# A change to a kernel

A Trainium2 kernel in raw Bass. Each change is traced through the code before it is run; then its result is given, and at the end why.

## The inputs

From the reference program:

~~~python
kernel_name = 'mk_macaron_d2_jaxref_r8_6e0142'
~~~

The reference program's inputs, by name, type and shape:

~~~text
L0_attn_x: float32 [8, 256, 128]
L0_attn_ln_gamma: float32 [128]
L0_attn_ln_beta: float32 [128]
L0_attn_w_qkv: float32 [128, 3072]
L0_attn_w_out: float32 [1024, 128]
L0_attn_b_out: float32 [128]
L0_ffn_ew: float32 [6, 3]
L0_ffn_act_w: float32 [6]
L0_ffn_We: float32 [20, 128, 128]
L0_ffn_be: float32 [20, 128]
L0_ffn_Wq: float32 [6, 128, 128]
L0_ffn_Wk: float32 [6, 128, 128]
L0_ffn_Wv: float32 [6, 128, 128]
L0_ffn_Wo: float32 [6, 128, 128]
L0_ffn_ln_g: float32 [128]
L0_ffn_ln_b: float32 [128]
L1_attn_in_proj_w: float32 [512, 128]
L1_attn_conv1d_w: float32 [256, 1, 4]
L1_attn_conv1d_bias: float32 [256]
L1_attn_x_proj_w: float32 [96, 256]
L1_attn_dt_proj_w: float32 [256, 64]
L1_attn_dt_proj_b: float32 [256]
L1_attn_A_log: float32 [256, 16]
L1_attn_D: float32 [256]
L1_attn_conv1db_w: float32 [256, 1, 4]
L1_attn_conv1db_bias: float32 [256]
L1_attn_x_projb_w: float32 [96, 256]
L1_attn_dt_projb_w: float32 [256, 64]
L1_attn_dt_projb_b: float32 [256]
L1_attn_A_b_log: float32 [256, 16]
L1_attn_D_b: float32 [256]
L1_attn_out_proj_w: float32 [128, 256]
L1_attn_fft_conv_w: float32 [512, 512, 5]
L1_attn_fft_conv_b: float32 [512]
L1_ffn_gate_w: float32 [128, 8]
L1_ffn_w1: float32 [8, 128, 64]
L1_ffn_w2: float32 [8, 64, 128]
L1_ffn_w3: float32 [8, 128, 64]
~~~

## The kernel

This version passes the check below. Parts that the changes do not touch are left out, as marked.

~~~python
from contextlib import ExitStack
import numpy as np
import concourse.bass as bass
from concourse import mybir
F32 = mybir.dt.float32
ALU = mybir.AluOpType
ACT = mybir.ActivationFunctionType
AX = mybir.AxisListType
P = 128
D = 128
B, N = 8, 256
TOK = B * N
TT = TOK // P
NODES = 6
HEADS, DH = 8, 16
SLOT = 32
GROUP = P // SLOT
NG = HEADS // GROUP
# ... lines 19 to 21 left out
def node_sources(c):
    nsrc = min(c + 1, 5)
    first = c - nsrc
    edge = sum(min(i + 1, 5) for i in range(c))
    return (c, first + 1, first + nsrc // 2 + 1), (edge + nsrc - 1, edge, edge + nsrc // 2)
class Kernel:
    def __init__(self, nc, d, ctx):
        self.nc, self.d, self.ctx, self.sems = nc, d, ctx, {}
        self.x = self.sb("x", [P, TT, D])
        self.xT = self.sb("xT", [P, TOK])
        self.ident = self.sb("ident", [P, P])
        self.eps = self.sb("eps", [P, 1])
        self.eps6 = self.sb("eps6", [P, 1])
    def sb(self, name, shape, ctx=None, dt=F32):
        return (ctx or self.ctx).enter_context(self.nc.sbuf_tensor(f"sb_{name}", shape, dt))
    def psum(self, name, shape, ctx, dt=F32):
        return ctx.enter_context(self.nc.psum_tensor(f"ps_{name}", shape, dt))
# ... lines 39 to 42 left out
        if id(ctx) not in self.sems:
# ... lines 44 to 47 left out
def load_phase(k, gb):
    nc = k.nc
    with ExitStack() as ctx:
        loaded = k.sem("loaded", ctx)
# ... lines 52 to 62 left out
def norm_phase(k, tag, times=1, affine=None):
    nc = k.nc
    with ExitStack() as ctx:
# ... lines 66 to 70 left out
        tp = k.psum(f"{tag}_tp", [P, 4, 512], ctx)
# ... lines 72 to 122 left out
class FfnWeights:
    def __init__(self, k, ctx):
        self.wq = k.sb("ffn_wq", [P, NODES, D], ctx)
        self.wk = k.sb("ffn_wk", [P, NODES, D], ctx)
        self.wv = k.sb("ffn_wv", [P, NODES, D], ctx)
        self.we = k.sb("ffn_we", [P, NODES, D], ctx)
        self.wo = k.sb("ffn_wo", [P, NODES, D], ctx)
        self.bq = k.sb("ffn_bq", [P, NODES], ctx)
        self.bk = k.sb("ffn_bk", [P, NODES], ctx)
        self.bo = k.sb("ffn_bo", [P, NODES], ctx)
        self.identb = k.sb("ffn_identb", [P, P], ctx, BF16)
        self.hot = k.sb("ffn_hot", [P, HEADS], ctx)
def ffn_prepare(k, w):
    nc, d = k.nc, k.d
    with ExitStack() as ctx:
# ... lines 138 to 140 left out
        wv = k.sb("prep_wv", [P, NODES, D], ctx)
        wo = k.sb("prep_wo", [P, NODES, D], ctx)
# ... lines 143 to 151 left out
        loaded = k.sem("prep_loaded", ctx)
# ... lines 153 to 204 left out
class Item:
    def __init__(self, c, b, parity):
        self.c, self.b, self.parity = c, b, parity
        self.n = b + B * c
# ... lines 209 to 214 left out
        for back in range(STAGES):
# ... lines 216 to 224 left out
    for late in range(1, STAGES):
        step(*[None] * late, *[Item(NODES - 1, B - 1 - i, (1 + i) % 2) for i in range(STAGES - late)])
def ffn_phase(k, w, tag):
    nc, d = k.nc, k.d
    with ExitStack() as ctx:
# ... lines 230 to 232 left out
        stack = k.sb(f"{tag}_stack", [P, 2, 2, HEADS, N], ctx, BF16)
# ... lines 234 to 236 left out
        mx = k.sb(f"{tag}_mx", [P, 2, HEADS], ctx)
        mr = k.sb(f"{tag}_mr", [P, 2, HEADS], ctx)
        mp = k.sb(f"{tag}_mp", [P, 2, 3, HEADS], ctx, BF16)
        pt = k.sb(f"{tag}_pt", [P, 2, NG, 2, GROUP, N], ctx)
        cs = k.sb(f"{tag}_cs", [P, NG, N], ctx)
        rsum = k.sb(f"{tag}_rsum", [P, NG, 2, GROUP], ctx)
# ... lines 243 to 262 left out
            def step(f, a, m, t):
                if not f:
                    return
                out = scr[f.parity]
                here = 16 * (f.n + 1)
                sp.wait_ge(s["p3_sb"], here)
                sp.dma_start(out.rearrange("t p n -> p t n"), parts[:, f.parity, :, :]).then_inc(s["scr_in"], 16)
                for g in range(NG):
                    if f.later(2):
                        sp.wait_ge(s["st_ps"], 4 * f.n - 6 + 2 * g)
                    if g == 0:
                        sp.wait_ge(s["scr_in"], here)
                    row = 0
                    for n in RUNS:
                        src = bass.AP(out.tensor, g * GROUP * N,
                                      [[HEADS * N, n * DH], [(6 - n) * P * N, 2], [N, GROUP], [1, N]])
                        sp.dma_start(stack[row:row + n * DH, f.parity, :, g * GROUP:(g + 1) * GROUP, :], src)\
                            .then_inc(s[f"stack{g}"], 16)
                        row += n * DH
            ffn_schedule(sp, step)
        @block.tensor
        def _(pe):
            def scores(a, j):
                g, half, pair = j // 4, j // 2 % 2, j % 2
                if j % 4 == 0:
                    pe.wait_ge(s[f"stack{g}"], 16 * len(RUNS) * (a.n + 1))
                if a.later(1) or j >= 2:
                    pe.wait_ge(s["mx_sb"], a.n * 8 + (j - 1))
                if a.later(1) and j == 0:
                    pe.wait_ge(s["mc_sb"], a.n)
                for h in range(2):
                    last = nc.tensor.matmul(s_bank[j % 2][:, h, :],
                                            stack[0:ROWS, a.parity, 0, g * GROUP + pair * 2 + h, half * P:(half + 1) * P],
                                            stack[0:ROWS, a.parity, 1, g * GROUP + pair * 2 + h, :], start=True, stop=True)
                last.then_inc(s["s_ps"], 1)
            def scores_t(m, i):
                g, half = divmod(i, 2)
# ... lines 300 to 305 left out
            def context(t, g):
                pe.wait_ge(s["pt_sb"], t.n * 4 + 2 * g + 2)
                for half in range(2):
                    for h in range(GROUP):
                        last = nc.tensor.matmul(act_bank[h * SLOT:(h + 1) * SLOT, g * N:(g + 1) * N],
                                                v[:, t.parity, half, g * GROUP + h, :],
                                                pt[:, t.parity, g, half, h, :], start=half == 0, stop=half == 1,
                                                tile_position=(0, h * SLOT))
                last.then_inc(s["ctx_ps"], 1)
# ... lines 315 to 332 left out
            def step(f, a, m, t):
# ... lines 334 to 354 left out
                if t:
                    if m:
                        pe.wait_ge(s["v_sb"], m.n + 1)
# ... lines 358 to 395 left out
        def _(dve):
# ... lines 397 to 404 left out
            def step(f, a, m, t):
                if m:
                    dve.wait_ge(s["mx_sb"], m.n * 8 + 8)
                    nc.vector.tensor_scalar(mp[:, :, 0, :], mx[:, :, :], -1.0, None, ALU.mult).then_inc(s["m1_sb"], 1)
# ... lines 409 to 414 left out
                    nc.vector.tensor_tensor(mp[:, :, 2, :], mr[:, :, :], mp[:, :, 1, :], ALU.subtract).then_inc(s["mp_sb"], 1)
                if f:
                    first_rest(f)
                if m:
                    dve.wait_ge(s["mc_sb"], m.n + 1)
                    nc.vector.tensor_copy(stack[ROWS:ROWS + MAXROWS, m.parity, 0, :, :],
                                          mrow[ROWS:ROWS + MAXROWS, :].rearrange("p (o n) -> p o n", o=1)
                                          .broadcast_to([MAXROWS, HEADS, N])).then_inc(s["m_sb"], 1)
# ... lines 423 to 425 left out
                if t:
                    dve.wait_ge(s["ct_ps"], t.n + 1)
                    ct = mix_bank[:, :].rearrange("p (g a h e) -> p g a h e", g=NG, a=2, h=GROUP)
                    nc.vector.reciprocal(rsum[:, :, :, :], ct[:, :, :, :, SUMROW]).then_inc(s["rsum_sb"], 1)
# ... lines 430 to 436 left out
                for j in range(8):
                    if a:
                        g, half, pair = j // 4, j // 2 % 2, j % 2
                        dve.wait_ge(s["s_ps"], a.n * 8 + j + 1)
                        head = g * GROUP + pair * 2
                        nc.vector.tensor_reduce(mx[:, half, head:head + 2], s_bank[j % 2][:, :, :], AX.X, ALU.max)\
                            .then_inc(s["mx_sb"], 1)
                    if t and j == 5:
                        dve.wait_ge(s["out_ps"], t.n + 1)
                        nc.vector.tensor_scalar(slice_of(nodes[t.c + 1], t), mix_bank[:, 0:N], w.bo[:, t.c:t.c + 1], None,
                                                ALU.add).then_inc(s["node_sb"], 1)
            nc.vector.memset(stack[ROWS:P, :, :, :, :], 0.0).then_inc(s["rows_set"], 1)
# ... lines 449 to 455 left out
        def _(pool):
            def step(f, a, m, t):
                if m:
                    if m.later(2):
                        pool.wait_ge(s["v_ps"], m.n - 1)
                    wait_inputs(pool, m)
                    nc.gpsimd.tensor_copy(vsrc[:, m.parity, :], slice_of(nodes[node_sources(m.c)[0][2]], m))\
                        .then_inc(s["vsrc_sb"], 1)
                if f:
                    pool.wait_ge(s["p2_sb"], f.n + 1)
                    nc.gpsimd.tensor_tensor(parts[:, f.parity, 2:4, :], r1[:, :, :], parts[:, f.parity, 1:5:3, :], ALU.subtract)\
                        .then_inc(s["p3_sb"], 16)
# ... lines 468 to 472 left out
        def _(act):
            def step(f, a, m, t):
                if m:
                    act.wait_ge(s["v_ps"], m.n + 1)
                    nc.scalar.activation(v[:, m.parity, :, :, 0:DH],
                                         act_bank[:, 0:N].rearrange("p (a h e) -> p a h e", a=2, h=HEADS),
                                         ACT.Copy).then_inc(s["v_sb"], 1)
                if f:
# ... lines 481 to 483 left out
                    for i, bias in enumerate((w.bq, w.bk)):
                        last = nc.scalar.activation(parts[:, f.parity, 5 * i, :], mix_bank[:, i * N:(i + 1) * N], ACT.Identity,
                                                    bias=bias[:, f.c:f.c + 1])
# ... lines 487 to 498 left out
                for i in range(4):
                    if m:
                        g, half = divmod(i, 2)
                        act.wait_ge(s["st_ps"], m.n * 4 + i + 1)
                        nc.scalar.activation(pt[:, m.parity, g, half, :, :], t_bank[i % 2][:, :, :], ACT.Exp)\
                            .then_inc(s["pt_sb"], 1)
                    if t and i == 1:
                        act.wait_ge(s["cb_ps"], t.n + 1)
                        nc.scalar.activation(cf[:, :], act_bank[:, 0:N], ACT.Copy).then_inc(s["cf_sb"], 1)
# ... lines 508 to 511 left out
def ffn_end(k, tag, node, banks):
    nc = k.nc
    with ExitStack() as ctx:
# ... lines 515 to 520 left out
        loaded = k.sem(f"{tag}_gb_loaded", ctx)
# ... lines 522 to 527 left out
        def _(sp):
            sp.dma_start(gb[:, :, :], k.d["ln_gb"].partition_broadcast(P)).then_inc(loaded, 16)
# ... lines 530 to 539 left out
        def _(act):
            for g in range(TT // 4):
                act.wait_ge(tok_ps, g + 1)
                flat = banks[g // 2][:, :, :].rearrange("p a n -> p (a n)")
                nc.scalar.activation(y[:, 4 * g:4 * g + 4, :].rearrange("p t d -> p (t d)"),
                                     flat[:, (g % 2) * 512:(g % 2 + 1) * 512], ACT.Copy).then_inc(tok_sb, 1)
            act.wait_ge(step_done, 2 * TT)
            nc.scalar.activation(sd[:, :], mv[:, :, 1], ACT.Sqrt, bias=k.eps6[:, :]).then_inc(sd_done, 1)
        @block.vector
        def _(dve):
# ... lines 550 to 558 left out
                nc.vector.bn_aggr(mv[:, t, :], stats[:, t, :]).then_inc(step_done, 1)
            dve.wait_ge(loaded, 16)
            chained(nc.vector.tensor_scalar(gb[:, :, :], gb[:, :, :], 0.5, None, ALU.mult), 2 * TT + 1)
            chained(nc.vector.tensor_tensor(y[:, :, :], y[:, :, :], mv[:, :, 0:1].broadcast_to([P, TT, D]), ALU.subtract),
                    2 * TT + 2)
            dve.wait_ge(sd_done, 1)
            chained(nc.vector.reciprocal(rs[:, :], sd[:, :]), 2 * TT + 3)
            chained(nc.vector.tensor_tensor(y[:, :, :], y[:, :, :],
                                            rs[:, :].rearrange("p (t o) -> p t o", o=1).broadcast_to([P, TT, D]), ALU.mult),
                    2 * TT + 4)
            chained(nc.vector.tensor_tensor(y[:, :, :], y[:, :, :], gb[:, 0:1, :].broadcast_to([P, TT, D]), ALU.mult),
                    2 * TT + 5)
            chained(nc.vector.tensor_tensor(y[:, :, :], y[:, :, :], gb[:, 1:2, :].broadcast_to([P, TT, D]), ALU.add),
# ... lines 572 to 629 stand in the diff
                sp.dma_start(t[tuple([slice(None)] * len(t.shape))], d[n]).then_inc(s["loaded"], 16)
# ... lines 631 to 777 stand in the diff
    EH = EXPERTS * HID
    CH = EH // P
    with ExitStack() as ctx:
        wg = k.sb(f"{tag}_wg", [P, EXPERTS], ctx)
        w1 = k.sb(f"{tag}_w1", [P, EH], ctx)
        w3 = k.sb(f"{tag}_w3", [P, EH], ctx)
        w2 = k.sb(f"{tag}_w2", [P, CH, D], ctx)
        lg = k.sb(f"{tag}_lg", [P, TT, EXPERTS], ctx)
        mx = k.sb(f"{tag}_mx", [P, TT], ctx)
        tot = k.sb(f"{tag}_tot", [P, TT], ctx)
        best = k.sb(f"{tag}_best", [P, TT, 8], ctx)
        rest = k.sb(f"{tag}_rest", [P, TT, EXPERTS], ctx)
        gate = k.sb(f"{tag}_gate", [P, TT, EXPERTS], ctx)
        xb = k.sb(f"{tag}_xb", [P, 2, P], ctx)
# ... lines 792 to 795 left out
        a1 = [k.psum(f"{tag}_a1{i}", [P, EH], ctx) for i in range(2)]
        a3 = [k.psum(f"{tag}_a3{i}", [P, EH], ctx) for i in range(2)]
        tp = [k.psum(f"{tag}_tp{i}", [P, CH, P], ctx) for i in range(2)]
# ... lines 799 to 813 left out
        def _(sp):
            for t, n in loads:
                sp.dma_start(t[tuple([slice(None)] * len(t.shape))], d[n]).then_inc(s["loaded"], 16)
        @block.tensor
        def _(pe):
            pe.wait_ge(s["loaded"], 16 * len(loads))
# ... lines 820 to 823 left out
            def up(t, p):
                pe.wait_ge(s["xb_sb"], t + 1)
# ... lines 826 to 828 left out
                nc.tensor.matmul(a3[p][:, :], xb[:, p, :], w3[:, :], start=True, stop=True).then_inc(s["a_ps"], 1)
            def turn(t, p):
                pe.wait_ge(s["h_sb"], t + 1)
                for c in range(CH):
                    last = nc.tensor.transpose(tp[p][:, c, :], h[:, p, c * P:(c + 1) * P], k.ident[:, :])
                last.then_inc(s["tp_ps"], 1)
            def down(t, p):
                pe.wait_ge(s["hT_sb"], t + 1)
                if later(t, 1):
                    pe.wait_ge(s["x_sb"], t - 1)
# ... lines 839 to 841 left out
            def two(pair):
# ... lines 843 to 858 left out
        def _(pool):
            def fetch(t, p):
                if later(t, 1):
                    pool.wait_ge(s["a_ps"], t - 1)
                nc.gpsimd.tensor_copy(xb[:, p, :], k.xT[:, bass.ds(t * P, P)] if not isinstance(t, int)
                                      else k.xT[:, t * P:(t + 1) * P]).then_inc(s["xb_sb"], 1)
            def multiply(t, p):
                pool.wait_ge(s["g_sb"], t + 1)
                if later(t, 1):
                    pool.wait_ge(s["tp_ps"], t - 1)
                nc.gpsimd.tensor_tensor(h[:, p, :], u1[:, p, :], u3[:, p, :], ALU.mult).then_inc(s["h_sb"], 1)
            def two(pair):
# ... lines 871 to 882 left out
        def _(act):
            act.wait_ge(s["chain"], 2)
            nc.scalar.activation(lg[:, :, :], lg[:, :, :], ACT.Exp).then_inc(s["exp_sb"], 1)
            def step(t, p):
                act.wait_ge(s["u_sb"], t + 1)
                nc.scalar.activation(u1[:, p, :], u1[:, p, :], ACT.Silu).then_inc(s["g_sb"], 1)
                act.wait_ge(s["tp_ps"], t + 1)
                nc.scalar.activation(hT[:, p, :, :], tp[p][:, :, :], ACT.Copy).then_inc(s["hT_sb"], 1)
            schedule(act, step)
        @block.vector
        def _(dve):
# ... lines 894 to 916 left out
            def finish(t, p):
                dve.wait_ge(s["y_ps"], t + 1)
                xs = k.x[:, bass.ds(t, 1), :] if not isinstance(t, int) else k.x[:, t:t + 1, :]
                yv = yp[p][:, 0:D].rearrange("p (o d) -> p o d", o=1)
                nc.vector.scalar_tensor_tensor(xs, yv, 0.5, xs, ALU.mult, ALU.add).then_inc(s["x_sb"], 1)
            def scale(t, p):
# ... lines 923 to 931 left out
            def two(pair):
# ... lines 933 to 950 left out
class Seq:
    def __init__(self, b, parity):
        self.b, self.parity = b, parity
# ... lines 954 to 963 left out
def mamba_phase(k):
    nc, d = k.nc, k.d
    with ExitStack() as ctx:
# ... lines 967 to 982 left out
        xb = k.sb("mb_xb", [P, 2, N], ctx)
# ... lines 984 to 1039 left out
        def _(pe):
            def project(f, slot):
# ... lines 1042 to 1073 left out
            def frequency(m, slot):
                seen = m.b * FREQ
                def turn(n, bank, fn):
                    since(pe, "f_sb", seen + max(n - 1, 0))
                    fn(f_bank[bank]).then_inc(s["f_ps"], 1)
# ... lines 1079 to 1156 left out
            def project_out(o, f, m):
                pe.wait_ge(s["yt_sb"], o.b + 1)
                if f:
                    pe.wait_ge(s["sz_sb"], f.b + 1)
                elif m:
                    pe.wait_ge(s["u_sb"], 2 * m.b + 2)
                else:
                    pe.wait_ge(s["x_sb"], o.b)
                for half in range(2):
                    for c in range(DC):
                        last = nc.tensor.matmul(w_bank[:, 0, half * P:(half + 1) * P], yf[:, c, half * P:(half + 1) * P],
                                                wop[:, c, :], start=c == 0, stop=c == DC - 1)
                last.then_inc(s["o_ps"], 1)
            def step(f, m, o):
                for slot in range(8):
                    if m:
                        spread(m, slot)
                        frequency(m, slot)
                    if o and slot == 0:
                        total(o, UNITS - 1)
                    if m and slot:
                        total(m, slot - 1)
                    if f:
                        project(f, slot)
                    if o and slot == OUT_SLOT:
                        project_out(o, f, m)
# ... lines 1183 to 1187 left out
        def _(act):
# ... lines 1189 to 1223 left out
            def decay(m, un, chunks=range(DC)):
# ... lines 1225 to 1228 left out
                for c in chunks:
                    for i in range(SG):
                        n = g * SG + i
                        last = nc.scalar.activation(da[:, un % 2, c, i, 1:N], dl[:, m.parity, r, c, 1:N], ACT.Exp,
                                                    scale=an[:, r, c, n:n + 1])
# ... lines 1234 to 1267 left out
            def step(f, m, o):
# ... lines 1269 to 1275 left out
                for slot in range(8):
# ... lines 1277 to 1282 left out
                    if o and slot == 1:
                        act.wait_ge(s["mv_sb"], DC * (o.b + 1))
                        nc.scalar.activation(sd[:, :], mv[:, :, 1], ACT.Sqrt, bias=k.eps[:, :]).then_inc(s["sd_sb"], 1)
# ... lines 1286 to 1289 left out
            act.wait_ge(s["loaded"], 16 * len(loads))
            nc.scalar.activation(an[:, :, :, :], an[:, :, :, :], ACT.Exp).then_inc(s["an_exp"], 1)
            act.wait_ge(s["consts"], 1)
            act.wait_ge(s["zeroed"], 3)
            mamba_schedule(act, step)
        @block.vector
        def _(dve):
            def front(f, slot):
# ... lines 1298 to 1314 left out
                elif slot in (3, 5):
# ... lines 1316 to 1320 left out
                    nc.vector.tensor_tensor(bcr[:, :], w_bank[:, 0, :], bc[:, f.parity, r, :], ALU.subtract).then_inc(s["bcr_sb"], 1)
# ... lines 1322 to 1370 left out
            def energy(o):
                dve.wait_ge(s["f_sb"], FREQ * (o.b + 1))
                nc.vector.tensor_tensor(vv[:, :, :], sq[:, :, 0:N], sq[:, :, N:2 * N], ALU.add).then_inc(s["sq2_sb"], 1)
            def gather(o):
                n = o.b + 1
                nc.vector.tensor_reduce(zo[:, :], sz[:, o.parity, :, :], AX.X, ALU.max).then_inc(s["zmax"], 1)
                dve.wait_ge(s["zmax"], 2 * n - 1)
                nc.vector.tensor_scalar(nzo[:, :], zo[:, :], -1.0, None, ALU.mult).then_inc(s["zmax"], 1)
# ... lines 1379 to 1381 left out
                dve.wait_ge(s["v_sb"], n)
# ... lines 1383 to 1390 left out
                nc.vector.tensor_tensor(yf[:, :, :], yf[:, :, :], yr[:, :, ::-1], ALU.add).then_inc(s["ysum_sb"], 1)
                dve.wait_ge(s["ysum_sb"], n)
                dve.wait_ge(s["st_sb"], DC * n)
                nc.vector.tensor_tensor(yf[:, :, :], yf[:, :, :], sz[:, o.parity, :, :], ALU.mult).then_inc(s["ym_sb"], 1)
                for c in range(DC):
                    nc.vector.bn_aggr(mv[:, c, :], st[:, c, :]).then_inc(s["mv_sb"], 1)
            def combine(o):
                n = o.b + 1
                dve.wait_ge(s["sd_sb"], n)
                nc.vector.reciprocal(rs[:, :], sd[:, :]).then_inc(s["rs_sb"], 1)
# ... lines 1401 to 1407 left out
                nc.vector.tensor_tensor(yf[:, :, :], yf[:, :, :], vv[:, :, :], ALU.add).then_inc(s["yt_sb"], 1)
            def add_output(o):
                dve.wait_ge(s["o_ps"], o.b + 1)
                xs = k.x[:, bass.ds(o.b * 2, 2), :] if not isinstance(o.b, int) else k.x[:, 2 * o.b:2 * o.b + 2, :]
                nc.vector.tensor_tensor(xs, xs, w_bank[:, 0, :].rearrange("p (t e) -> p t e", t=2), ALU.add)\
                    .then_inc(s["x_sb"], 1)
            def step(f, m, o):
                if o:
                    energy(o)
                for slot in range(8):
                    if m:
                        scan(m, slot)
                        if slot == SU:
                            collect(m, 0)
                    if o:
                        if slot == 0:
                            gather(o)
                        elif slot == 1:
                            combine(o)
                        elif slot == OUT_SLOT:
                            add_output(o)
                    if f:
                        front(f, slot)
            nc.vector.memset(da[:, :, :, :, 0:1], 0.0).then_inc(s["zeroed"], 1)
            nc.vector.memset(xp[:, :, :, 0:TAPS - 1], 0.0).then_inc(s["zeroed"], 1)
            nc.vector.memset(fc[:, :, :], 0.0).then_inc(s["zeroed"], 1)
            dve.wait_ge(s["an_exp"], 1)
            nc.vector.tensor_scalar(an[:, :, :, :], an[:, :, :, :], -1.0, None, ALU.mult).then_inc(s["consts"], 1)
# ... lines 1436 to 1439 left out
        def _(pool):
            def step(f, m, o):
                if f:
                    if positive(f.b - 1):
                        pool.wait_ge(s["z_ps"], f.b - 1)
                        pool.wait_ge(s["f_ps"], (f.b - 2) * FREQ + 1)
                    xs = k.xT[:, bass.ds(f.b * N, N)] if not isinstance(f.b, int) else k.xT[:, f.b * N:(f.b + 1) * N]
                    nc.gpsimd.tensor_copy(xb[:, f.parity, :], xs).then_inc(s["xb_sb"], 1)
                if m:
                    for un in range(UNITS):
                        n = m.b * UNITS + un + 1
                        hb = h[:, un % 2, :, :, :]
                        pool.wait_ge(s["hc_sb"], n)
                        nc.gpsimd.tensor_tensor(hb[:, :, 0:2, :], hb[:, :, 0:2, :], hb[:, :, 2:4, :], ALU.add)\
                            .then_inc(s["half_sb"], 1)
                        pool.wait_ge(s["half_sb"], n)
                        nc.gpsimd.tensor_tensor(hb[:, :, 0, :], hb[:, :, 0, :], hb[:, :, 1, :], ALU.add).then_inc(s["hs_sb"], 1)
# ... lines 1457 to 1467 left out
def program(nc, d, phases=PHASES):
    with ExitStack() as ctx:
# ... lines 1470 to 1474 left out
        for n, phase in enumerate(phases):
# ... lines 1476 to 1484 left out
            elif phase == "attn":
                attn_phase(k)
            elif phase.startswith("moe"):
                moe_phase(k, f"m{n}")
            else:
                mamba_phase(k)
        store_phase(k)
        weights.close()
def layout(i):
    f = np.float32
    a = {n: np.asarray(v) for n, v in i.items()}
    x = a["L0_attn_x"].reshape(TT, P, D).transpose(1, 0, 2)
    edges = np.array([node_sources(c)[1] for c in range(NODES)])
    we = a["L0_ffn_We"][edges]
# ... lines 1499 to 1510 stand in the diff
    inverse = np.concatenate([np.concatenate([cos2, sin2], 1), np.concatenate([-sin2, cos2], 1)]) / N
    m = {n: a["L1_attn_" + n] for n in ("conv1d_w", "conv1db_w", "conv1d_bias", "conv1db_bias", "x_proj_w", "x_projb_w", "dt_proj_w",
                                        "dt_projb_w", "dt_proj_b", "dt_projb_b", "A_log", "A_b_log", "D", "D_b", "fft_conv_w")}
    def both(forward, backward):
        v = np.stack([m[forward], m[backward]])
        return v.reshape(2, DC, P, *v.shape[2:]).transpose(2, 0, 1, *range(3, v.ndim + 1))
    xpw = np.zeros((P, 2, DC, 2, P), f)
    for r, n in enumerate(("x_proj_w", "x_projb_w")):
        wt = m[n].T.reshape(DC, P, DT_RANK + 2 * STATE).transpose(1, 0, 2)
        for i in range(3):
            xpw[:, r, :, 0, i * 2 * STATE:(i + 1) * 2 * STATE] = wt[:, :, DT_RANK:]
        xpw[:, r, :, 1, :DT_RANK] = wt[:, :, :DT_RANK]
    dtw = np.zeros((P, 2, CH_I), f)
    dtw[:DT_RANK] = np.stack([m["dt_proj_w"].T, m["dt_projb_w"].T], 1)
    w13 = {n: a[f"L1_ffn_{n}"].transpose(1, 0, 2).reshape(D, EXPERTS * HID) for n in ("w1", "w3")}
    return {
        "x": x,
        "ident": np.eye(P, dtype=f),
        "weT": we.transpose(3, 1, 0, 2),
        "weq": we[:, 0].transpose(1, 0, 2),
        "wq": by_dim(a["L0_ffn_Wq"]),
        "wk": by_dim(a["L0_ffn_Wk"]),
        "wv": a["L0_ffn_Wv"].transpose(1, 0, 2),
        "wo": a["L0_ffn_Wo"].transpose(1, 0, 2),
        "be": a["L0_ffn_be"][edges].transpose(2, 1, 0),
        "ew": np.broadcast_to(a["L0_ffn_ew"].T, (P, 3, NODES)),
# ... lines 1537 to 1545 stand in the diff
        "cvw": both("conv1d_w", "conv1db_w")[:, :, :, 0],
        "cvb": both("conv1d_bias", "conv1db_bias"),
        "xpw": xpw,
        "dtw": dtw,
        "dtb": both("dt_proj_b", "dt_projb_b"),
        "alog": both("A_log", "A_b_log"),
        "dp": both("D", "D_b"),
        "wop": rows(a["L1_attn_out_proj_w"].T),
        "pick": ((slot % (2 * STATE) == np.arange(2 * STATE)) & (slot < 6 * STATE)).astype(f),
        "fa": rows(np.concatenate([cos2, -sin2], 1)).astype(f),
        "gm": rows(np.concatenate([cos2, -sin2, sin2], 1)).reshape(P, DC, 3, CH_I).astype(f),
        "gi": rows(inverse).astype(f),
        "cw": m["fft_conv_w"].transpose(1, 2, 0).reshape(XC_CH, P, FREQ_TAPS, 2 * CH_I).transpose(1, 0, 2, 3),
        "cb": a["L1_attn_fft_conv_b"].reshape(XC_CH, P).T,
# ... lines 1560 to 1562 left out
        "w2": a["L1_ffn_w2"].reshape(EXPERTS * HID // P, P, D).transpose(1, 0, 2),
        "ln_gb": np.stack([a["L0_ffn_ln_g"], a["L0_ffn_ln_b"]]),
# ... lines 1565 to 1577 left out
~~~

## The check

Each version is built for the chip and then run in the instruction-level simulator with its race detector on. The run must end, and the outputs must be finite and agree with the reference within bounds. A version can fail by a data race, a semaphore race, a deadlock, NaN or inf, wrong values, a read of memory that it has not written, or a refusal by the build. The simulator fills memory that was never written with NaN and refuses most reads of bytes that still belong to an earlier tile. The race detector takes semaphore waits and drains, with what follows from them, as order. Queue order serves between TensorE's matmuls and transposes, except in the row-tile case below; on another engine it does not order a compute instruction's write after an earlier compute instruction's read, whatever the distance. It also counts as data races, when nothing orders them, two engines on one PSUM bank and 32-partition quadrant, reads included; two matmuls from different row tiles of one tiling mode into one bank and quadrant; and two Pool instructions in which different Q7 cores both read or both write the same 16 partitions, the cores being counted from each operand's start partition. A wait on an engine's compute instruction covers its earlier compute instructions. Most reads of SBUF or PSUM bytes last written under another tensor's name are refused, padding included.

## Change 1, to the kernel above

~~~diff
--- before.py
+++ after.py
@@ -572,58 +572,47 @@
                     2 * TT + 6)
             nc.vector.tensor_tensor(k.x[:, :, :], k.x[:, :, :], y[:, :, :], ALU.add)
 HA, DA = 16, 64
-PAIRS = HA // 2
+QUADS = HA // 4
+HALF = DA // 2
+UNITS_A = B * QUADS
+SOFT_LAG, TURN_LAG, PROJ_LAG = 2, 3, 4
 VBUFS = 4
 class Unit:
-    def __init__(self, b, p):
-        self.b, self.p, self.n = b, p, b * PAIRS + p
-def attn_schedule(engine, step):
-    def units(b, p, first=False):
-        out = []
-        for back in range(4):
-            if p >= back:
-                out.append(Unit(b, p - back))
-            else:
-                out.append(None if first else Unit(b - 1, p - back + PAIRS))
-        return out
-    for p in range(PAIRS):
-        step(*units(0, p, first=True))
-    with engine.Fori(1, B) as b:
-        for p in range(PAIRS):
-            step(*units(b, p))
-    for late in range(1, 4):
-        step(*([None] * late + [Unit(B - 1, PAIRS - 1 - i) for i in range(4 - late)]))
+    def __init__(self, n):
+        self.n = n
+        self.b, self.p = divmod(n, QUADS)
+        self.two = n % 2
+def attn_unit(step, lag):
+    return Unit(step - lag) if 0 <= step - lag < UNITS_A else None
 def attn_phase(k):
     nc, d = k.nc, k.d
     with ExitStack() as ctx:
-        wqk = k.sb("at_wqk", [P, 4, HA * DA], ctx)
+        wqk = k.sb("at_wqk", [P, 4, QUADS, P], ctx)
         wv = k.sb("at_wv", [P, HA * DA], ctx)
-        wo = k.sb("at_wo", [P, PAIRS, D], ctx)
+        wo = k.sb("at_wo", [P, HA // 2, D], ctx)
         rope = k.sb("at_rope", [P, 2, N], ctx)
         bo = k.sb("at_bo", [P, D], ctx)
-        xb = k.sb("at_xb", [P, N], ctx)
-        rot = k.sb("at_rot", [P, 2, 2, N], ctx)
-        q = k.sb("at_q", [P, 2, N], ctx)
-        km = k.sb("at_km", [P, 2, 2, N], ctx)
-        v = k.sb("at_v", [P, VBUFS, 2, 2, DA], ctx)
-        mx = k.sb("at_mx", [P, 2, 4], ctx)
-        nmx = k.sb("at_nmx", [P, 2, 4], ctx)
-        rsum = k.sb("at_rsum", [P, 2, 4], ctx)
-        rinv = k.sb("at_rinv", [P, 2, 4], ctx)
-        pr = k.sb("at_pr", [P, 2, 4, N], ctx)
-        pt = k.sb("at_pt", [P, 2, 2, N], ctx)
-        cx = k.sb("at_cx", [P, N], ctx)
-        plain = k.psum("at_plain", [P, 2, N], ctx)
-        swapped = k.psum("at_swapped", [P, 2, N], ctx)
-        sc = k.psum("at_sc", [P, 4, N], ctx)
-        tp = k.psum("at_tp", [P, 2, 2, N], ctx)
+        turned = k.sb("at_turned", [P, 2, 2, 2, N], ctx)
+        rot = k.sb("at_rot", [P, 2, 2, 2, N], ctx)
+        v = k.sb("at_v", [P, VBUFS, 2, 4, DA], ctx)
+        mx = k.sb("at_mx", [P, 2, 8], ctx)
+        nmx = k.sb("at_nmx", [P, 2, 8], ctx)
+        rsum = k.sb("at_rsum", [P, 2, 8], ctx)
+        rinv = k.sb("at_rinv", [P, 2, 8], ctx)
+        pr = k.sb("at_pr", [P, 2, 8, N], ctx)
+        pt = k.sb("at_pt", [P, 4, 2, N], ctx)
+        cx = k.sb("at_cx", [P, 2, 2, N], ctx)
+        sc = [k.psum(f"at_sc{h}", [P, 2, N], ctx) for h in range(4)]
+        tp = [k.psum(f"at_tp{i}", [P, 2, N], ctx) for i in range(2)]
+        proj = k.psum("at_proj", [P, 2, N], ctx)
         vc = k.psum("at_vc", [P, 2, N], ctx)
-        op = k.psum("at_op", [P, 512], ctx)
-        names = ["loaded", "zeroed", "bias", "xb_sb", "proj_ps", "v_ps", "v_sb", "rot_sb", "q_sb", "km_sb", "sc_ps", "mx_sb", "nmx_sb",
-                 "pr_sb", "rinv_sb", "pn_sb", "tp_ps", "pt_sb", "cx_ps", "cx_sb", "op_ps", "x_sb"]
+        names = ["loaded", "bias", "proj_ps", "rope_sb", "rot_sb", "v_ps", "v_sb", "sc_ps", "mx_sb", "nmx_sb",
+                 "pr_sb", "rinv_sb", "pn01_sb", "pn23_sb", "tp_ps", "pt_sb", "cx_ps", "cx_sb", "op_ps", "x_sb"]
         s = {n: k.sem(f"at_{n}", ctx) for n in names}
         block = ctx.enter_context(nc.Block())
         loads = [(wqk, "wqk"), (wv, "wv1"), (wo, "wout"), (rope, "rope")]
+        steps = range(UNITS_A + PROJ_LAG)
+        scale = float(DA) ** -0.5
         @block.sync
         def _(sp):
             for t, n in loads:
@@ -631,147 +620,209 @@
             sp.dma_start(bo[:, :], d["b_out"].partition_broadcast(P)).then_inc(s["loaded"], 16)
         @block.tensor
         def _(pe):
-            def step(f, m, t, u):
+            def project(f, which):
+                if f.n or which:
+                    pe.wait_ge(s["rope_sb"], 2 * f.n + which)
+                for half in range(2):
+                    last = nc.tensor.matmul(proj[:, half, :], wqk[:, 2 * which + half, f.p, :], k.xT[:, f.b * N:(f.b + 1) * N],
+                                            start=True, stop=True)
+                last.then_inc(s["proj_ps"], 1)
+            def values(f, o):
+                if o:
+                    pe.wait_ge(s["x_sb"], o.n + 1)
+                elif f.n:
+                    pe.wait_ge(s["v_sb"], f.n)
+                for half in range(2):
+                    last = nc.tensor.matmul(vc[:, half, :], k.xT[:, f.b * N + half * P:f.b * N + (half + 1) * P],
+                                            wv[:, f.p * N:(f.p + 1) * N], start=True, stop=True)
+                last.then_inc(s["v_ps"], 1)
+            def scores(m):
+                pe.wait_ge(s["rot_sb"], 4 * m.n + 4)
+                if m.n:
+                    pe.wait_ge(s["pr_sb"], 4 * m.n)
+                for qh in range(2):
+                    for half in range(2):
+                        for h in range(4):
+                            rows = slice(h * HALF, (h + 1) * HALF)
+                            last = nc.tensor.matmul(sc[h][:, qh, :], rot[rows, m.two, 0, half, qh * P:(qh + 1) * P],
+                                                    rot[rows, m.two, 1, half, :], start=half == 0, stop=half == 1,
+                                                    tile_position=(h * HALF, 0))
+                last.then_inc(s["sc_ps"], 1)
+            def turn(t, h):
+                pe.wait_ge(s[("pn01_sb", "pn23_sb")[h // 2]], t.n + 1)
+                if t.n or h >= 2:
+                    pe.wait_ge(s["pt_sb"], 4 * t.n + h - 1)
+                for qh in range(2):
+                    for kh in range(2):
+                        last = nc.tensor.transpose(tp[h % 2][:, kh, qh * P:(qh + 1) * P],
+                                                   pr[:, t.two, 2 * h + qh, kh * P:(kh + 1) * P], k.ident[:, :])
+                last.then_inc(s["tp_ps"], 1)
+            def context(t):
+                f = attn_unit(t.n, -TURN_LAG)
+                o = attn_unit(t.n, 1)
+                pe.wait_ge(s["pt_sb"], 4 * t.n + 4)
                 if f:
-                    if not isinstance(f.n, int) or f.n:
-                        pe.wait_ge(s["rot_sb"], f.n)
-                    xs = k.xT[:, bass.ds(f.b * N, N)] if not isinstance(f.b, int) else k.xT[:, f.b * N:(f.b + 1) * N]
-                    for i in range(4):
-                        bank = plain if i < 2 else swapped
-                        last = nc.tensor.matmul(bank[:, i % 2, :], wqk[:, i, f.p * P:(f.p + 1) * P], xs, start=True, stop=True)
-                    last.then_inc(s["proj_ps"], 1)
-                if f:
-                    pe.wait_ge(s["xb_sb"], f.b + 1)
-                    if u:
-                        pe.wait_ge(s["cx_sb"], u.n + 1)
-                    elif f.n:
-                        pe.wait_ge(s["v_sb"], f.n)
-                    for half in range(2):
-                        last = nc.tensor.matmul(vc[:, 0, half * P:(half + 1) * P], xb[:, half * P:(half + 1) * P],
-                                                wv[:, f.p * P:(f.p + 1) * P], start=True, stop=True)
-                    last.then_inc(s["v_ps"], 1)
-                if m:
-                    pe.wait_ge(s["q_sb"], m.n + 1)
-                    pe.wait_ge(s["km_sb"], m.n + 1)
-                    if not isinstance(m.n, int) or m.n:
-                        pe.wait_ge(s["pr_sb"], m.n)
-                    for h in range(2):
-                        for qh in range(2):
-                            last = nc.tensor.matmul(sc[:, 2 * h + qh, :], q[:, m.p % 2, qh * P:(qh + 1) * P],
-                                                    km[:, m.p % 2, h, :], start=True, stop=True)
-                    last.then_inc(s["sc_ps"], 1)
-                if t:
-                    pe.wait_ge(s["pn_sb"], t.n + 1)
-                    if not isinstance(t.n, int) or t.n:
-                        pe.wait_ge(s["pt_sb"], 2 * t.n)
-                    for h in range(2):
-                        for qh in range(2):
-                            for kh in range(2):
-                                last = nc.tensor.transpose(tp[:, h, kh, qh * P:(qh + 1) * P],
-                                                           pr[:, t.p % 2, 2 * h + qh, kh * P:(kh + 1) * P], k.ident[:, :])
-                        last.then_inc(s["tp_ps"], 1)
-                if u:
-                    pe.wait_ge(s["cx_sb"], u.n + 1)
-                    if u.p == 0 and (not isinstance(u.b, int) or u.b):
-                        pe.wait_ge(s["x_sb"], u.b)
-                    for half in range(2):
-                        last = nc.tensor.matmul(op[:, half * P:(half + 1) * P], cx[:, half * P:(half + 1) * P], wo[:, u.p, :],
-                                                start=u.p == 0 and half == 0, stop=u.p == PAIRS - 1, skip_group_check=True)
-                    last.then_inc(s["op_ps"], 1)
-                if t:
-                    pe.wait_ge(s["pt_sb"], 2 * t.n + 2)
-                    if f:
-                        pe.wait_ge(s["v_sb"], f.n + 1)
+                    pe.wait_ge(s["v_sb"], f.n + 1)
+                elif o:
+                    pe.wait_ge(s["x_sb"], o.n + 1)
+                for pair in range(2):
                     for kh in range(2):
                         for h in range(2):
-                            last = nc.tensor.matmul(vc[h * DA:(h + 1) * DA, 1, :], v[:, t.p % VBUFS, kh, h, :],
-                                                    pt[:, h, kh, :], start=kh == 0, stop=kh == 1, tile_position=(0, h * DA))
-                    last.then_inc(s["cx_ps"], 1)
+                            last = nc.tensor.matmul(vc[h * DA:(h + 1) * DA, pair, :], v[:, t.n % VBUFS, kh, 2 * pair + h, :],
+                                                    pt[:, 2 * pair + h, kh, :], start=kh == 0, stop=kh == 1,
+                                                    tile_position=(0, h * DA))
+                last.then_inc(s["cx_ps"], 1)
+            def project_out(o):
+                pe.wait_ge(s["cx_sb"], o.n + 1)
+                for half in range(2):
+                    for pair in range(2):
+                        last = nc.tensor.matmul(vc[:, 0, half * P:(half + 1) * P], cx[:, o.two, pair, half * P:(half + 1) * P],
+                                                wo[:, 2 * o.p + pair, :], start=pair == 0, stop=pair == 1)
+                last.then_inc(s["op_ps"], 1)
             pe.wait_ge(s["loaded"], 16 * (len(loads) + 1))
-            pe.wait_ge(s["zeroed"], 1)
-            attn_schedule(pe, step)
+            for step in steps:
+                f, m = attn_unit(step, 0), attn_unit(step, SOFT_LAG)
+                t, o = attn_unit(step, TURN_LAG), attn_unit(step, PROJ_LAG)
+                if m:
+                    scores(m)
+                if t:
+                    turn(t, 2)
+                    turn(t, 3)
+                if f:
+                    project(f, 0)
+                if o:
+                    project_out(o)
+                if f:
+                    values(f, o)
+                    project(f, 1)
+                if t:
+                    context(t)
+                if m:
+                    turn(m, 0)
+                    turn(m, 1)
         @block.vector
         def _(dve):
-            def step(f, m, t, u):
-                if t:
-                    dve.wait_ge(s["pr_sb"], t.n + 1)
-                    nc.vector.reciprocal(rinv[:, t.p % 2, :], rsum[:, t.p % 2, :]).then_inc(s["rinv_sb"], 1)
-                    dve.wait_ge(s["rinv_sb"], t.n + 1)
-                    for i in range(4):
-                        last = nc.vector.tensor_scalar(pr[:, t.p % 2, i, :], pr[:, t.p % 2, i, :], rinv[:, t.p % 2, i:i + 1],
-                                                       None, ALU.mult)
-                    last.then_inc(s["pn_sb"], 1)
-                if f:
-                    dve.wait_ge(s["proj_ps"], f.n + 1)
-                    if not isinstance(f.n, int) or f.n:
-                        dve.wait_ge(s["q_sb"], f.n)
-                        dve.wait_ge(s["km_sb"], f.n)
-                    for i, bank in enumerate((plain, swapped)):
-                        last = nc.vector.tensor_tensor(rot[:, i, :, :], bank[:, :, :],
-                                                       rope[:, i:i + 1, :].broadcast_to([P, 2, N]), ALU.mult)
-                    last.then_inc(s["rot_sb"], 1)
-                if m:
+            def rotate(f, which):
+                dve.wait_ge(s["proj_ps"], 2 * f.n + which + 1)
+                if f.n:
+                    dve.wait_ge(s["rot_sb"], 4 * f.n - 2 + 2 * which)
+                for i in range(2):
+                    last = nc.vector.tensor_tensor(turned[:, which, i, :, :], proj[:, :, :],
+                                                   rope[:, i:i + 1, :].broadcast_to([P, 2, N]), ALU.mult)
+                last.then_inc(s["rope_sb"], 1)
+            def row_max(m, pair):
+                if pair == 0:
                     dve.wait_ge(s["sc_ps"], m.n + 1)
-                    nc.vector.tensor_reduce(mx[:, m.p % 2, :], sc[:, :, :], AX.X, ALU.max).then_inc(s["mx_sb"], 1)
-                    dve.wait_ge(s["mx_sb"], m.n + 1)
-                    nc.vector.tensor_scalar(nmx[:, m.p % 2, :], mx[:, m.p % 2, :], -(float(DA) ** -0.5), None, ALU.mult)\
-                        .then_inc(s["nmx_sb"], 1)
-                if f:
-                    dve.wait_ge(s["rot_sb"], f.n + 1)
-                    if not isinstance(f.n, int) or f.n >= 2:
-                        dve.wait_ge(s["sc_ps"], f.n - 1)
-                    for h in range(2):
-                        rows = slice(h * DA, (h + 1) * DA)
-                        last = nc.vector.tensor_tensor(km[rows, f.p % 2, h, :], rot[rows, 0, 1, :], rot[rows, 1, 1, :], ALU.add)
-                    last.then_inc(s["km_sb"], 1)
-                if u and u.p == PAIRS - 1:
-                    dve.wait_ge(s["op_ps"], u.n + 1)
-                    xs = k.x[:, bass.ds(u.b * 2, 2), :] if not isinstance(u.b, int) else k.x[:, 2 * u.b:2 * u.b + 2, :]
-                    nc.vector.tensor_tensor(xs, xs, op[:, 0:N].rearrange("p (t d) -> p t d", t=2), ALU.add)\
-                        .then_inc(s["x_sb"], 1)
-            nc.vector.memset(km[:, :, :, :], 0.0).then_inc(s["zeroed"], 1)
+                for h in (2 * pair, 2 * pair + 1):
+                    last = nc.vector.tensor_reduce(mx[:, m.two, 2 * h:2 * h + 2], sc[h][:, :, :], AX.X, ALU.max)
+                last.then_inc(s["mx_sb"], 1)
+                dve.wait_ge(s["mx_sb"], 2 * m.n + pair + 1)
+                nc.vector.tensor_scalar(nmx[:, m.two, 4 * pair:4 * pair + 4], mx[:, m.two, 4 * pair:4 * pair + 4], -scale,
+                                        None, ALU.mult).then_inc(s["nmx_sb"], 1)
+            def invert(m, pair):
+                dve.wait_ge(s["pr_sb"], 4 * m.n + 2 * pair + 2)
+                nc.vector.reciprocal(rinv[:, m.two, 4 * pair:4 * pair + 4], rsum[:, m.two, 4 * pair:4 * pair + 4])\
+                    .then_inc(s["rinv_sb"], 1)
+            def normalize(m):
+                dve.wait_ge(s["rinv_sb"], 2 * m.n + 1)
+                for i in range(4):
+                    last = nc.vector.tensor_scalar(pr[:, m.two, i, :], pr[:, m.two, i, :], rinv[:, m.two, i:i + 1],
+                                                   None, ALU.mult)
+                last.then_inc(s["pn01_sb"], 1)
+            def add(o):
+                dve.wait_ge(s["op_ps"], o.n + 1)
+                if o.n:
+                    dve.wait_ge(s["x_sb"], o.n)
+                xs = k.x[:, 2 * o.b:2 * o.b + 2, :]
+                nc.vector.tensor_tensor(xs, xs, vc[:, 0, :].rearrange("p (t d) -> p t d", t=2), ALU.add)\
+                    .then_inc(s["x_sb"], 1)
             dve.wait_ge(s["loaded"], 16 * (len(loads) + 1))
             nc.vector.tensor_tensor(k.x[:, :, :], k.x[:, :, :],
                                     bo[:, :].rearrange("p (o d) -> p o d", o=1).broadcast_to([P, TT, D]), ALU.add)\
                 .then_inc(s["bias"], 1)
             dve.wait_ge(s["bias"], 1)
-            attn_schedule(dve, step)
+            for step in steps:
+                f, m, o = attn_unit(step, 0), attn_unit(step, SOFT_LAG), attn_unit(step, PROJ_LAG)
+                if m:
+                    row_max(m, 0)
+                if f:
+                    rotate(f, 0)
+                if o:
+                    add(o)
+                if m:
+                    row_max(m, 1)
+                    invert(m, 0)
+                    normalize(m)
+                if f:
+                    rotate(f, 1)
+                if m:
+                    invert(m, 1)
         @block.gpsimd
         def _(pool):
-            def step(f, m, t, u):
+            def rotate(f, which):
+                pool.wait_ge(s["rope_sb"], 2 * f.n + which + 1)
+                if f.n >= 2:
+                    pool.wait_ge(s["sc_ps"], f.n - 1)
+                nc.gpsimd.tensor_tensor(rot[:, f.two, which, 0, :], turned[:, which, 0, 0, :], turned[:, which, 1, 1, :],
+                                        ALU.subtract).then_inc(s["rot_sb"], 1)
+                nc.gpsimd.tensor_tensor(rot[:, f.two, which, 1, :], turned[:, which, 0, 1, :], turned[:, which, 1, 0, :],
+                                        ALU.add).then_inc(s["rot_sb"], 1)
+            def normalize(m):
+                pool.wait_ge(s["rinv_sb"], 2 * m.n + 2)
+                for i in range(4, 8):
+                    last = nc.gpsimd.tensor_scalar(pr[:, m.two, i, :], pr[:, m.two, i, :], rinv[:, m.two, i:i + 1],
+                                                   None, ALU.mult)
+                last.then_inc(s["pn23_sb"], 1)
+            for step in steps:
+                f, m = attn_unit(step, 0), attn_unit(step, SOFT_LAG)
                 if f:
-                    if f.p == 0:
-                        if not isinstance(f.b, int) or f.b:
-                            pool.wait_ge(s["v_ps"], f.n)
-                        xs = k.xT[:, bass.ds(f.b * N, N)] if not isinstance(f.b, int) else k.xT[:, f.b * N:(f.b + 1) * N]
-                        nc.gpsimd.tensor_copy(xb[:, :], xs).then_inc(s["xb_sb"], 1)
-                    pool.wait_ge(s["rot_sb"], f.n + 1)
-                    if not isinstance(f.n, int) or f.n >= 2:
-                        pool.wait_ge(s["sc_ps"], f.n - 1)
-                    nc.gpsimd.tensor_tensor(q[:, f.p % 2, :], rot[:, 0, 0, :], rot[:, 1, 0, :], ALU.add).then_inc(s["q_sb"], 1)
-            pool.wait_ge(s["zeroed"], 1)
-            attn_schedule(pool, step)
+                    rotate(f, 0)
+                    rotate(f, 1)
+                if m:
+                    normalize(m)
         @block.scalar
         def _(act):
-            def step(f, m, t, u):
+            def evacuate(t, h):
+                act.wait_ge(s["tp_ps"], 4 * t.n + h + 1)
+                if t.n and h == 0:
+                    act.wait_ge(s["cx_ps"], t.n)
+                nc.scalar.activation(pt[:, h, :, :], tp[h % 2][:, :, :], ACT.Copy).then_inc(s["pt_sb"], 1)
+            def context(o):
+                act.wait_ge(s["cx_ps"], o.n + 1)
+                if o.n >= 2:
+                    act.wait_ge(s["op_ps"], o.n - 1)
+                nc.scalar.activation(cx[:, o.two, :, :], vc[:, :, :], ACT.Copy).then_inc(s["cx_sb"], 1)
+            def exponent(m, h):
+                act.wait_ge(s["nmx_sb"], 2 * m.n + h // 2 + 1)
+                if m.n >= 2 and h == 0:
+                    act.wait_ge(s["tp_ps"], 4 * (m.n - 1))
+                for i in (2 * h, 2 * h + 1):
+                    last = nc.scalar.activation(pr[:, m.two, i, :], sc[h][:, i % 2, :], ACT.Exp, scale=scale,
+                                                bias=nmx[:, m.two, i:i + 1], accum_out=rsum[:, m.two, i:i + 1])
+                last.then_inc(s["pr_sb"], 1)
+            for step in steps:
+                f, m = attn_unit(step, 0), attn_unit(step, SOFT_LAG)
+                t, o = attn_unit(step, TURN_LAG), attn_unit(step, PROJ_LAG)
+                if t:
+                    evacuate(t, 0)
+                    evacuate(t, 1)
+                if o:
+                    context(o)
+                if t:
+                    evacuate(t, 2)
+                    evacuate(t, 3)
+                if m:
+                    exponent(m, 0)
+                    exponent(m, 1)
                 if f:
                     act.wait_ge(s["v_ps"], f.n + 1)
-                    nc.scalar.activation(v[:, f.p % VBUFS, :, :, :],
-                                         vc[:, 0, :].rearrange("p (a h e) -> p a h e", a=2, h=2), ACT.Copy).then_inc(s["v_sb"], 1)
-                if t:
-                    for h in range(2):
-                        act.wait_ge(s["tp_ps"], 2 * t.n + h + 1)
-                        nc.scalar.activation(pt[:, h, :, :], tp[:, h, :, :], ACT.Copy).then_inc(s["pt_sb"], 1)
-                if m:
-                    act.wait_ge(s["nmx_sb"], m.n + 1)
-                    for i in range(4):
-                        last = nc.scalar.activation(pr[:, m.p % 2, i, :], sc[:, i, :], ACT.Exp, scale=float(DA) ** -0.5,
-                                                    bias=nmx[:, m.p % 2, i:i + 1], accum_out=rsum[:, m.p % 2, i:i + 1])
-                    last.then_inc(s["pr_sb"], 1)
-                if t:
-                    act.wait_ge(s["cx_ps"], t.n + 1)
-                    nc.scalar.activation(cx[:, :], vc[:, 1, :], ACT.Copy).then_inc(s["cx_sb"], 1)
-            attn_schedule(act, step)
+                    if f.n >= VBUFS:
+                        act.wait_ge(s["cx_ps"], f.n - VBUFS + 1)
+                    nc.scalar.activation(v[:, f.n % VBUFS, :, :, :],
+                                         vc[:, :, :].rearrange("p a (h e) -> p a h e", h=4), ACT.Copy).then_inc(s["v_sb"], 1)
+                if m:
+                    exponent(m, 2)
+                    exponent(m, 3)
 EXPERTS, HID = 8, 64
 def moe_phase(k, tag):
     nc, d = k.nc, k.d
@@ -1499,12 +1550,9 @@
     def by_dim(w):
         return w.reshape(NODES, D, HEADS, DH).transpose(1, 0, 3, 2).reshape(D, NODES, D)
     slot = np.arange(P)[:, None]
-    wqkv = a["L0_attn_w_qkv"].reshape(D, 3, HA, 2, DA // 2)
-    qk = wqkv[:, :2]
-    half = DA // 2
+    wqkv = a["L0_attn_w_qkv"].reshape(D, 3, QUADS, 4, 2, HALF)
     angle = np.arange(N)[:, None] / 10000.0 ** (np.arange(0, DA, 2) / DA)[None, :]
-    sin, cos = np.sin(angle).T, np.cos(angle).T
-    rope = np.stack([np.tile(cos, (4, 1)), np.tile(np.concatenate([-sin, sin]), (2, 1))], 1).astype(f)
+    rope = np.stack([np.tile(np.cos(angle).T, (4, 1)), np.tile(np.sin(angle).T, (4, 1))], 1).astype(f)
     cos2 = np.cos(2 * np.pi * (np.outer(np.arange(N), np.arange(N)) % N) / N)
     sin2 = np.sin(2 * np.pi * (np.outer(np.arange(N), np.arange(N)) % N) / N)
     rows = lambda m: m.reshape(-1, P, m.shape[1]).transpose(1, 0, 2)
@@ -1537,9 +1585,9 @@
         "aw": np.broadcast_to(a["L0_ffn_act_w"], (P, NODES)),
         "hot": ((slot >= ROWS) & (slot < ROWS + MAXROWS) & ((slot - ROWS) % HEADS == np.arange(HEADS))).astype(f),
         "at_gb": np.stack([a["L0_attn_ln_gamma"], a["L0_attn_ln_beta"]], 1),
-        "wqk": np.concatenate([qk, qk[:, :, :, ::-1]], 1).reshape(D, 4, HA * DA),
+        "wqk": wqkv[:, :2].transpose(0, 1, 4, 2, 3, 5).reshape(D, 4, QUADS, P),
         "wv1": wqkv[:, 2].reshape(D, HA * DA),
-        "wout": a["L0_attn_w_out"].reshape(PAIRS, P, D).transpose(1, 0, 2),
+        "wout": a["L0_attn_w_out"].reshape(HA // 2, P, D).transpose(1, 0, 2),
         "b_out": a["L0_attn_b_out"],
         "rope": rope,
         "win": a["L1_attn_in_proj_w"].T,
~~~

### Trace

1. The hunks, in order.
   - Constants: `PAIRS` goes; `QUADS=4`, `HALF=32`, `UNITS_A=32` and lags 2, 3, 4 come in. `Fori` becomes a Python loop over 36 steps.
   - Tensors: new `turned`, double-buffered `rot` and `cx`, and `pr` with 8 rows. PSUM is `sc[0..3]`, `tp[0..1]`, `proj`, `vc`. Semaphores gain `rope_sb`, `pn01_sb`, `pn23_sb` and lose `zeroed`, `xb_sb`, `q_sb`, `km_sb`.
   - PE: row-tiled scores, plus `turn`, `context`, `project_out`, all sharing `vc` with `values`.
   - DVE, Pool and ACT are rewritten; Pool gains half of the normalisation.
   - `layout`: `wqk` and `rope` are repacked.

2. Space. Each PSUM tensor is 2×256×4 = 2048 bytes, one bank: 4+2+1+1 = 8 banks, exactly the eight. In SBUF the new large tensors are `turned` 8 KiB, `rot` 8, `v` 8, `pr` 16, `pt` 8 and `cx` 4, while `wqk` drops from 16 to 8. Growth is roughly 17 KiB, far from the limit against the visible residents.

3. Do layout and arithmetic agree? `wqkv[:, :2].transpose(0, 1, 4, 2, 3, 5)` gives (D, 2, half, quad, head, 32), so index `2 * which + half` selects q or k and its half, and head h sits at partitions 32h to 32h+31. `rope` is cos and sin tiled four times, [128, 2, 256]. Pool forms x1·cos − x2·sin and x2·cos + x1·sin, which is the old rotation with its sign moved into the subtract. The scores sum both halves. `wv[:, f.p * N:(f.p + 1) * N]` is four heads of 64. `wo[:, 2 * o.p + pair, :]` holds heads 4p+2·pair and the next, matching `vc[h * DA:...]`. The values hold.

4. Are the row tiles legal? `tile_position=(h * HALF, 0)` matches the operands' start partitions 0/32/64/96, K=32, M=128. The Trainium skill (TensorE) allows those positions and measures four row tiles. Each tile h writes only `sc[h]`, its own bank, so no two row tiles meet in a bank. Within a bank, half 0 starts and half 1 adds before the qh=1 start clears the bits; qh=0 is finished by then. The closing `sc_ps` is on the last matmul, and a wait on it covers the earlier ones.

5. `proj`: can PE overwrite it before DVE has read it? `project(f,0)` waits `rope_sb` 2f, `project(f,1)` waits 2f+1. Each rotate increments once after both reads. Unit 0 needs none for `which` 0. Closed.

6. `turned` and `rot`. DVE waits `rot_sb` 4f−2+2·which; for f=1 that is 2, then 4. Pool adds 2 per rotate, so 2 means unit 0's q is consumed and 4 its k. Pool at f=2 waits `sc_ps` 1, the scores of unit 0, the last reader of slot 0. PE waits `rot_sb` 4m+4. Closed.

7. `sc` among PE, DVE and ACT. `row_max(m,1)` reads banks 2, 3 while ACT may read banks 0, 1; `exponent(m,2)` waits `nmx_sb` 2m+2, after DVE's reads of 2, 3. ACT's first two wait 2m+1. The next scores wait `pr_sb` 4m, every exponent of unit m−1, each of which followed DVE. No bank is shared at once.

8. `tp`: turn order is unit 0 h=0, 1 (end of step 2), h=2, 3 (step 3), then unit 1 h=0. The wait `4 * t.n + h - 1` gives 1 for h=2, 2 for h=3, 3 for unit 1 h=0: each the evacuation of the same bank two turns earlier. ACT waits `tp_ps` 4t+h+1. Counts agree.

9. `vc` has three uses, the riskiest place.
   - Steps 0 to 3: `values(f)` waits `v_sb` f; at step 3 `context(0)` waits `v_sb` 4.
   - Step 4: `project_out(0)` waits `cx_sb` 1, ACT having read both rows; `values(4)` waits `x_sb` 1, DVE's read; `context(1)` waits `v_sb` 5.
   - Step 17 repeats this with o=13: `cx_sb` 14, `x_sb` 14, `v_sb` 18, and `context(14)`.
   - Step 32: f is None, so `context(29)` takes the branch `elif o` and waits `x_sb` 29, o being 28. Steps 33 and 34 do the same. Step 35 has only `project_out(31)` after `cx_sb` 32.
   Each new writer follows the last reader. In `context`, the two h groups occupy different quadrants, so one start does not clear the other's bits; pair 1 starts after pair 0 ends. `project_out` completes a half before the next start.

10. `pr`, `rsum`, `rinv`, `mx`, `nmx` on reuse at m+2. `exponent(m+2,0)` waits `tp_ps` 4(m+1), all transposes of unit m, which followed `pn01_sb` and `pn23_sb`. So DVE's and Pool's in-place writes and reads of `rinv` are covered too. DVE's `invert(m+2)` waits `pr_sb`, which carries that order, so write after read on DVE does not lean on the queue. `rsum` rewriting follows `nmx_sb` 2(m+2)+1, issued on DVE after unit m's reciprocals. `mx` and `nmx` rewriting follow `sc_ps` m+3, which followed the `pr_sb` of unit m+1 and hence all of unit m. Same-unit chains wait `mx_sb`, `rinv_sb`.

11. `pt`, `v`, `cx`, `x`. `evacuate(t,0)` waits `cx_ps` t, the context of t−1; heads 1 to 3 come after that wait. `v` at f=4 waits `cx_ps` 1, the context of unit 0. `cx` at o=2 waits `op_ps` 1. `add(o)` waits `x_sb` o, and the first follows the `bias` wait. Closed.

12. Is there a cycle? Step S=10: ACT evacuates unit 7 h=0, 1, turned at the end of S=9, then runs `context(6)`, finished by PE at S=9. PE runs scores(8), turns 2, 3 of unit 7 (Pool's normalisation belongs to S=9), `project(10,0)`, and `project_out(6)` after ACT. DVE does maxima 0, rotate, add(6), which frees `values(10)`. ACT's exponents 0, 1 need only the first maxima; its v copy then needs `values(10)`, which by that point depends only on `add`. `context(7)` needs that copy and heads 2, 3, both ahead. DVE's `normalize` needs exponents 0, 1, and releases `turn(8,0)`. Exponents 2, 3 follow the v copy and release `invert(8,1)`, then Pool. Everything moves forward. At the tail ACT skips the v copy and `context` uses `x_sb`.

13. Operands. Pool touches only SBUF, with full 128-partition operands, so each core stays on its own partitions. Every DVE instruction has at most one PSUM input, and all start at partition 0. PE reads `k.xT` directly at static offsets; removing `zeroed` goes with removing `km`. `loaded` is 16×5 for PE and DVE. Whether an omitted line still names `PAIRS` cannot be seen; no printed line does.

14. Forecast: no fault was found. The riskiest access is the shared `vc` bank, closed by `pe.wait_ge(s["x_sb"], o.n + 1)` in `values` and in the tail branch of `context`, with `cx_sb` ahead of `project_out`. The remaining doubt is a builder rule on the fp32 row tiles. The version should pass.

Verdict before the run: it passes the check (chance of passing: 88 in 100).

### Result

The version passed the check. It also gave the right result on a Trainium2 chip.

## Why change 1 passed

A near version deadlocked:

~~~text
DeadlockException: Deadlock detected!
simulate(): machine quiescent with 14 timeline(s) still parked — deadlock:
  Core 0: PE waits for ACT, ACT waits for PE.
  The program has branches, so an instruction said to be still to come may never run.
  Core 0: PE is stuck at I-8615 (EventSemaphore, just before kernel.py:639): at_cx_sb (Sem117) is 0 and must be >= 1. ACT I-12029 (Activation, kernel.py:797) would add 1, but comes 8 instructions after I-12016, where ACT is stuck; 31 more instructions would add to it.
[cut]
~~~

From that version to this one:

~~~diff
--- before.py
+++ after.py
@@ -632,7 +632,4 @@
                     pe.wait_ge(s["x_sb"], o.n + 1)
                 elif f.n:
-                    t = attn_unit(f.n, PROJ_LAG - 1)
-                    if t:
-                        pe.wait_ge(s["cx_sb"], t.n + 1)
                     pe.wait_ge(s["v_sb"], f.n)
                 for half in range(2):
~~~

The most breakable place is the single PSUM bank `vc`, shared by `values`, `context` and `project_out`. Before the first `project_out`, in steps 1 to 3, `values` takes the branch `elif f.n:` and waits only for `pe.wait_ge(s["v_sb"], f.n)`. That suffices: until then only earlier `values` have written `vc`, and only ACT's copies into `v` have read it. `context(0)` comes later on PE in step 3, after `v_sb` 4. From step 4, `values` waits `x_sb` for `o.n + 1`, after ACT's `cx` copy and DVE's add.

The near version added `pe.wait_ge(s["cx_sb"], t.n + 1)` in that branch. `attn_unit(3, 3)` is unit 0, so `values(3)` demanded `cx_sb` 1. ACT's `context(0)` supplies it in step 4, after `cx_ps` 1 from PE's `context(0)`, queued behind that wait. The message shows exactly this: PE stuck with `at_cx_sb` 0 where 1 is needed, ACT's I-12029 8 instructions beyond its own stuck point. ACT is likely parked on `v_ps` 4 from `values(3)`; the message does not name that semaphore.

The deciding rule comes from code and message: a wait cannot depend on an instruction queued behind it on the same engine. The passing version has no such wait.

The trace in hindsight. Step 9 decided it: it gave `values` in steps 0 to 3 only `v_sb`, placed `context(0)` after it, and then followed each `vc` writer through the tail. Step 12 tested a cycle at S=10 and, in one sentence, at the tail, but not at step 3, where the near version parked.

Step 2 is false in "roughly 17 KiB": the listed tensors, together with the dropped `xb`, `q` and `km`, go from 44 to 60 KiB, and the four small ones add 128 bytes, so growth is 16 KiB and 128 bytes. Step 9 is also false in "Steps 0 to 3: `values(f)` waits `v_sb` f": `values(0)` has no such wait. Step 1 is false where it says that `turn` shares `vc`: `turn` writes only `tp`, and the stages on `vc` are `values`, `context` and `project_out`. Its list of lost semaphores also omits `pn_sb`.

The result settles step 14's doubt about the fp32 row tiles and step 13's about an omitted use of `PAIRS`. The reported chip run also gave the right result.

To carry over. When a re-pipelined kernel shares one PSUM bank among several stages, trace the start-up steps where a later stage is still absent: each wait for the bank must name or cover a past use of it, and its increment must not depend on PE work queued behind the wait.
